# A change to a kernel

A Trainium2 kernel in Tile. Each change is traced through the code before it is run; then its result is given, and at the end why.

## The inputs

The reference program's inputs, by name, type and shape:

~~~text
x: float32 [2, 2048, 512]
cond_1024: float32 [2, 512]
L0_cond_Wm: float32 [512, 3072]
L0_cond_bm: float32 [3072]
L0_cond_Lam_re: float32 [128]
L0_cond_Lam_im: float32 [128]
L0_cond_B_re: float32 [128, 512]
L0_cond_B_im: float32 [128, 512]
L0_cond_C_re: float32 [512, 128]
L0_cond_C_im: float32 [512, 128]
L0_cond_D_diag: float32 [512]
L0_cond_log_step: float32 [128]
L0_cond_Wc: float32 [512, 1024]
L0_cond_bc: float32 [1024]
L0_cond_W1: float32 [512, 2048]
L0_cond_b1: float32 [2048]
L0_cond_W2: float32 [2048, 512]
L0_cond_b2: float32 [512]
L1_cond_ln_g: float32 [512]
L1_cond_ln_b: float32 [512]
L1_cond_Wg: float32 [512, 512]
L1_cond_bg: float32 [512]
L1_cond_Wb: float32 [512, 512]
L1_cond_bb: float32 [512]
L1_cond_Wqkv: float32 [1536, 512]
L1_cond_bqkv: float32 [1536]
L1_cond_Wp: float32 [512, 512]
L1_cond_bp: float32 [512]
L1_cond_W1: float32 [2048, 512]
L1_cond_b1: float32 [2048]
L1_cond_W2: float32 [512, 2048]
L1_cond_b2: float32 [512]
~~~

## The kernel

This version passes the check below. Parts that the changes do not touch are left out, as marked.

~~~python
from contextlib import ExitStack
import concourse.bass as bass
import concourse.tile as tile
from concourse import mybir
from concourse.masks import make_identity
from concourse._compat import with_exitstack
F32 = mybir.dt.float32
HALF = mybir.dt.float32r
I32 = mybir.dt.int32
AF = mybir.ActivationFunctionType
ALU = mybir.AluOpType
AX = mybir.AxisListType
PSUM = bass.MemoryType.PSUM
DRAM = bass.MemoryType.DRAM
P = 128
EPS = 1e-5
ROUND = 12582912.0
LOG2E = 1.4426950408889634
LN2_HI = 0.693359375
LN2_LO = -2.12194440e-4
TWO_OVER_PI = 0.6366197723675814
PIO2_1 = 1.5703125
PIO2_2 = 4.837512969970703125e-4
PIO2_3 = 7.54978995489188216e-8
N_MOD = 10
SHIFT_A, SCALE_A, GATE_A, SHIFT_F, SCALE_F, GATE_F, SCALE_C, SHIFT_C, GAMMA, BETA = range(N_MOD)
V_D, V_B1, V_B2, V_LNG, V_LNB, V_BQ, V_BK, V_BV, V_BP = 40, 44, 60, 64, 68, 72, 76, 80, 84
V_LRE, V_LIM, V_STEP = 88, 89, 90
N_VECS = 91
# ... lines 30 to 51 left out
):
    nc = tc.nc
    NB, L, D = x.shape
    KC = D // P
    CH = 512
    TT = CH // P
    NCH = L // CH
    FC = w1.shape[1] // P
    NH, HD = 16, 32
    NG = D // P
    NKT = L // P
    NQ = L // CH
    const = ctx.enter_context(tc.tile_pool(name="const", bufs=1))
    small = ctx.enter_context(tc.tile_pool(name="small", bufs=2))
    dpool = ctx.enter_context(tc.tile_pool(name="dpool", bufs=1, space=DRAM))
    vec = const.tile([P, N_VECS], F32, name="vec")
    nc.sync.dma_start(vec, vecs)
    cond = const.tile([P, KC, NB], F32, name="cond")
    nc.sync.dma_start(cond, condT.rearrange("(k p) b -> p k b", p=P))
    ident = const.tile([P, P], F32, name="ident")
    make_identity(nc, ident)
    cond_q = const.tile([P, KC, 32], F32, name="cond_q")
    nc.gpsimd.memset(cond_q, 0.0)
    nc.gpsimd.tensor_copy(cond_q[:, :, :NB], cond)
    four = const.tile([P, NB], F32, name="four")
    mod = const.tile([P, N_MOD, KC, NB], F32, name="mod")
    u_scale = const.tile([P, KC, NB], F32, name="u_scale")
    z_scale = const.tile([P, KC, NB], F32, name="z_scale")
    z_shift = const.tile([P, KC, NB], F32, name="z_shift")
    gate_b2 = const.tile([P, KC, NB], F32, name="gate_b2")
    r_scale = const.tile([P, KC, NB], F32, name="r_scale")
    r_shift = const.tile([P, KC, NB], F32, name="r_shift")
    s_scale = const.tile([P, KC, NB], F32, name="s_scale")
    s_shift = const.tile([P, KC, NB], F32, name="s_shift")
    x2 = [dpool.tile([L, D], F32, name=f"x2_{b}") for b in range(NB)]
    kd = [dpool.tile([2, D, L], F32, name=f"kd_{b}") for b in range(NB)]
    qd = [dpool.tile([2, D, L], F32, name=f"qd_{b}") for b in range(NB)]
    vd = [dpool.tile([L, D], F32, name=f"vd_{b}") for b in range(NB)]
    od = [dpool.tile([D, L], F32, name=f"od_{b}") for b in range(NB)]
    sd = [dpool.tile([NH, L], F32, name=f"sd_{b}") for b in range(NB)]
    invd = [dpool.tile([NH, L], F32, name=f"invd_{b}") for b in range(NB)]
    def per_feature(at):
        return vec[:, at : at + KC].unsqueeze(2).to_broadcast([P, KC, NB])
    def rsqrt(v, y, n):
        nc.vector.tensor_scalar(
            y.bitcast(I32), v.bitcast(I32), -0.5, float(0x5F3759DF), ALU.mult, ALU.add
        )
        for _ in range(3):
            a = small.tile([P, n], F32, name="rs_a", tag=f"rs_a{n}")
            nc.vector.tensor_mul(a, y, y)
            b = small.tile([P, n], F32, name="rs_b", tag=f"rs_b{n}")
            nc.vector.tensor_mul(b, a, v)
            c = small.tile([P, n], F32, name="rs_c", tag=f"rs_c{n}")
            nc.vector.tensor_scalar(c, b, -0.5, 1.5, ALU.mult, ALU.add)
            nc.vector.tensor_mul(y, y, c)
    def ln_stats(src, n, mean, rstd):
        mv = small.tile([P, n, 2], F32, name="ln_mv", tag=f"ln_mv{n}")
        for t in range(n):
            st = small.tile([P, 6], F32, name="ln_st", tag="ln_st", bufs=4)
            nc.vector.bn_stats(st, src[:, t, :])
            nc.vector.bn_aggr(mv[:, t, :], st)
        v = small.tile([P, n], F32, name="ln_v", tag=f"ln_v{n}")
        nc.vector.tensor_scalar(v, mv[:, :, 1], EPS, None, ALU.add)
        nc.vector.tensor_copy(mean, mv[:, :, 0])
        rsqrt(v, rstd, n)
    def normalise(dst, src, mean, rstd, t):
        nc.vector.tensor_scalar(
            dst, src, mean[:, t : t + 1], rstd[:, t : t + 1], ALU.subtract, ALU.mult
        )
    def to_features(dst, xn, scale, shift, b, k, psum, tag):
        pt = psum.tile([P, CH], F32, name="pt_tf", tag=tag)
        for t in range(TT):
            nc.tensor.transpose(pt[:, t * P : (t + 1) * P], xn[:, t, k * P : (k + 1) * P], ident)
        nc.scalar.activation(
            dst[:, k, :], pt, AF.Identity,
            bias=shift[:, k, b : b + 1], scale=scale[:, k, b : b + 1],
        )
    def halves(hi, lo, psum, bias):
        nc.scalar.activation(hi, psum, AF.Identity, bias=bias, scale=1.0)
        nc.vector.scalar_tensor_tensor(lo, psum, bias, hi.bitcast(F32), ALU.add, ALU.subtract)
    def along_rows(dst, cols, psum, tag):
        pt = psum.tile([P, CH], F32, name="pt_ar", tag=tag)
        for k in range(KC):
            nc.tensor.matmul(
                pt[:, k * P : (k + 1) * P], cols[k].to_broadcast([P, P]), ident,
                start=True, stop=True,
            )
        nc.scalar.copy(dst, pt)
    ctx.enter_context(tc.manual_schedule())
    early, late = ExitStack(), ExitStack()
    xnp = late.enter_context(tc.tile_pool(name="xnp", bufs=1))
    xlate = late.enter_context(tc.tile_pool(name="xlate", bufs=1))
    wlate = late.enter_context(tc.tile_pool(name="wlate", bufs=1))
    work1 = late.enter_context(tc.tile_pool(name="work", bufs=2))
    banks = [late.enter_context(tc.tile_pool(name="ps_a", bufs=1, space=PSUM))]
    banks.append(early.enter_context(tc.tile_pool(name="ps_b", bufs=1, space=PSUM)))
    ps1 = early.enter_context(tc.tile_pool(name="ps", bufs=2, space=PSUM, side="right"))
    xpool = early.enter_context(tc.tile_pool(name="xpool", bufs=1, side="right"))
    wts = early.enter_context(tc.tile_pool(name="wts", bufs=1, side="right"))
    s5c = early.enter_context(tc.tile_pool(name="s5c", bufs=1, side="right"))
    gates = early.enter_context(tc.tile_pool(name="gates", bufs=1, side="right"))
    feat = early.enter_context(tc.tile_pool(name="feat", bufs=1, side="right"))
    s5w = early.enter_context(tc.tile_pool(name="s5w", bufs=1, side="right"))
    class Banks:
        def tile(self, shape, dtype, name, tag=None):
            banks.append(banks.pop(0))
            return banks[-1].tile(shape, dtype, name=name, tag="ps")
    ones = Banks()
    order = [(b, c) for b in range(NB) for c in range(NCH)]
    index = {bc: i for i, bc in enumerate(order)}
    xt, xns, fts = {}, {}, {}
    def load_x(b, c):
        i = index[b, c] % 3
        xt[b, c] = (xlate if i == 1 else xpool).tile([P, TT, D], F32, name=f"x_{b}_{c}", tag=f"x{i}")
        nc.sync.dma_start(
            xt[b, c], x[b, c * CH : (c + 1) * CH, :].rearrange("(t p) d -> p t d", p=P)
        )
    sources = [(w_mod, 512 * i) for i in range(6)] + [(w_c, 0), (w_c, 512), (w_gT, 0), (w_bT, 0)]
    wms = {}
    def load_mod(m, pool, tag):
        src, at = sources[m]
        wms[m] = pool.tile([P, KC, D], F32, name=f"wm{m}", tag=tag)
        nc.sync.dma_start(wms[m], src[:, at : at + D].rearrange("(k p) f -> p k f", p=P))
    def modulate(pm, *ms, first=0):
        for i, m in enumerate(ms, first):
            w = wms.pop(m)
            pq = ps1.tile([P, D], F32, name="pq", tag="ph")
# ... lines 179 to 182 left out
            quarters = work1.tile([P, D], F32, name="quarters", tag="hid", bufs=3)
# ... lines 184 to 187 left out
    def modulated(pm, *ms):
        for i, m in enumerate(ms):
            at = slice(i * KC * NB, (i + 1) * KC * NB)
            nc.vector.tensor_tensor(
                mod[:, m], pm[:, at].rearrange("p (k b) -> p k b", b=NB), per_feature(4 * m), ALU.add
            )
# ... lines 194 to 196 left out
    br = s5w.tile([P, D], F32, name="br", tag="m2")
    bi = s5w.tile([P, D], F32, name="bi", tag="m3")
    c2_re = s5c.tile([P, D], F32, name="c2_re")
    c2_im = s5c.tile([P, D], F32, name="c2_im")
# ... lines 201 to 208 left out
    w1_sb = wts.tile([P, KC, FC * P], F32, name="w1_sb")
    w2_sb = wts.tile([P, FC, D], F32, name="w2_sb")
# ... lines 211 to 215 left out
    def col(name):
        return s5c.tile([P, 1], F32, name=name)
    def ts(dst, a, s1, s2, op0, op1=None):
        if op1 is None:
            nc.vector.tensor_scalar(dst, a, s1, None, op0)
        else:
            nc.vector.tensor_scalar(dst, a, s1, s2, op0, op1)
    def stt(dst, a, s, b, op0, op1):
        nc.vector.scalar_tensor_tensor(dst, a, s, b, op0, op1)
    def poly(dst, r, cs):
        ts(dst, r, cs[-1], None, ALU.mult)
        for c in reversed(cs[1:-1]):
            stt(dst, dst, c, r, ALU.add, ALU.mult)
        ts(dst, dst, cs[0], None, ALU.add)
    def exp_full(dst, a, n):
        q, k, r = col(f"{n}q"), col(f"{n}k"), col(f"{n}r")
        ts(q, a, 88.0, -87.0, ALU.min, ALU.max)
        ts(k, q, LOG2E, ROUND, ALU.mult, ALU.add)
        ts(k, k, ROUND, None, ALU.subtract)
        stt(r, k, -LN2_HI, q, ALU.mult, ALU.add)
        stt(r, k, -LN2_LO, r, ALU.mult, ALU.add)
        poly(dst, r, [1.0, 1.0, 1 / 2, 1 / 6, 1 / 24, 1 / 120, 1 / 720, 1 / 5040])
        e = s5c.tile([P, 1], I32, name=f"{n}e")
        ts(e, k, 127.0, 8388608.0, ALU.add, ALU.mult)
        nc.vector.tensor_mul(dst, dst, e.bitcast(F32))
# ... lines 241 to 258 left out
    half, odd, turn, sign, even = col("half"), col("odd"), col("turn"), col("sign"), col("even")
    ts(half, qk, 0.5, -0.25, ALU.mult, ALU.add)
    ts(half, half, ROUND, ROUND, ALU.add, ALU.subtract)
    stt(odd, half, -2.0, qk, ALU.mult, ALU.add)
    ts(turn, half, 0.5, -0.25, ALU.mult, ALU.add)
    ts(turn, turn, ROUND, ROUND, ALU.add, ALU.subtract)
    stt(sign, turn, -2.0, half, ALU.mult, ALU.add)
    ts(sign, sign, -2.0, 1.0, ALU.mult, ALU.add)
    ts(even, odd, -1.0, 1.0, ALU.mult, ALU.add)
    t_re = s5c.tile([P, CH], F32, name="t_re")
    t_im = s5c.tile([P, CH], F32, name="t_im")
# ... lines 270 to 278 left out
    def phases():
        n = 1
        ta = s5w.tile([P, CH], F32, name="ta", tag="m0")
        tb = s5w.tile([P, CH], F32, name="tb", tag="m1")
        while n < CH:
            neg = s5c.tile([P, 1], F32, name="neg")
# ... lines 285 to 306 left out
    bT_re = s5c.tile([P, KC, P], F32, name="bT_re")
    bT_im = s5c.tile([P, KC, P], F32, name="bT_im")
    bb_re = s5w.tile([P, D], F32, name="bb_re", tag="m4")
    bb_im = s5w.tile([P, D], F32, name="bb_im", tag="m5")
# ... lines 311 to 313 left out
    stt(bb_im, bi, k_re, bb_im, ALU.mult, ALU.add)
    nc.gpsimd.tensor_scalar(c2_re, c2_re, 2.0, None, ALU.mult)
    nc.gpsimd.tensor_scalar(c2_im, c2_im, -2.0, None, ALU.mult)
    gate, last, bus, hs, pos, hids = {}, {}, {}, {}, {}, {}
    def gate_row(b, name, cols):
        g = gates.tile([P, D], F32, name=f"{name}_{b}", tag=name)
        along_rows(g, [cols[:, k, b : b + 1] for k in range(KC)], ones, None)
        gate[b, name] = g
    def normalised(b, c):
        xc = xt[b, c]
        mean = small.tile([P, TT], F32, name="mean")
        rstd = small.tile([P, TT], F32, name="rstd")
        ln_stats(xc, TT, mean, rstd)
        xn = xnp.tile([P, TT, D], F32, name="xn")
        for t in range(TT):
            normalise(xn[:, t, :], xc[:, t, :], mean, rstd, t)
        xns[b, c] = xn
    def features(b, c, k, scale, shift, tag):
        if k == 0:
            fts[b, c] = (wlate if tag == "hT" else feat).tile([P, KC, CH], F32, name="fT", tag=tag)
        to_features(fts[b, c], xns[b, c], scale, shift, b, k, ones, None)
    def tag_of(b, c):
        return f"f{index[b, c] % 2}"
    def s5_features(b, c, k):
        features(b, c, k, u_scale, mod[:, SHIFT_A], tag_of(b, c))
    def s5_in(b, c):
        uT = fts.pop((b, c))
        bu = []
        for w in (bT_re, bT_im):
            pu = ones.tile([P, CH], F32, name="pu")
            for k in range(KC):
                nc.tensor.matmul(pu, w[:, k, :], uT[:, k, :], start=k == 0, stop=k == KC - 1)
            bu.append(pu)
        bus[b, c] = bu
    def s5_turn(b, c):
        bu = bus.pop((b, c))
        m = [s5w.tile([P, CH], F32, name=f"m{i}") for i in range(6)]
        nc.vector.tensor_mul(m[0], bu[0], t_re)
        nc.vector.tensor_mul(m[3], bu[0], t_im)
        nc.vector.tensor_mul(m[1], bu[1], t_im)
        nc.vector.tensor_mul(m[2], bu[1], t_re)
        nc.vector.tensor_add(m[0], m[0], m[1])
        nc.gpsimd.tensor_tensor(m[2], m[2], m[3], ALU.subtract)
        bus[b, c] = m
    def s5_scan(b, c):
        m = bus.pop((b, c))
        d = decay.to_broadcast([P, CH])
        for src, dst, i in ((0, 1, 0), (2, 3, 1)):
            first = 0.0 if c == 0 else last[b, i]
            nc.vector.tensor_tensor_scan(m[dst], d, m[src], first, ALU.mult, ALU.add)
        h_re, h_im = m[0], m[4]
        nc.vector.tensor_mul(m[0], m[1], t_re)
        nc.gpsimd.tensor_mul(m[4], m[1], t_im)
        nc.vector.tensor_mul(m[2], m[3], t_im)
        nc.gpsimd.tensor_mul(m[5], m[3], t_re)
        nc.vector.tensor_sub(h_re, m[0], m[2])
        nc.gpsimd.tensor_tensor(h_im, m[4], m[5], ALU.add)
        for i, h in enumerate((h_re, h_im)):
            keep = small.tile([P, 1], F32, name=f"last{i}")
            nc.vector.tensor_copy(keep, h[:, CH - 1 : CH])
            last[b, i] = keep
        hs[b, c] = h_re, h_im
    def s5_direct(b, c, tiles=range(TT)):
        xc, xn = xt[b, c], xns[b, c]
        for t in tiles:
            nc.gpsimd.tensor_tensor(xn[:, t, :], xn[:, t, :], gate[b, "r_scale"], ALU.mult)
            nc.gpsimd.tensor_tensor(xc[:, t, :], xc[:, t, :], gate[b, "r_shift"], ALU.add)
            nc.gpsimd.tensor_tensor(xc[:, t, :], xc[:, t, :], xn[:, t, :], ALU.add)
    def s5_out(b, c, t):
        xc = xt[b, c]
        h_re, h_im = hs[b, c]
        cols = slice(t * P, (t + 1) * P)
        pa = ones.tile([P, CH], F32, name="pa")
        nc.tensor.matmul(pa, h_re[:, cols], c2_re, start=True, stop=False)
        nc.tensor.matmul(pa, h_im[:, cols], c2_im, start=False, stop=True)
        g = work1.tile([P, D], F32, name="gated")
        nc.vector.tensor_mul(g, pa, gate[b, "gate_a"])
        nc.gpsimd.tensor_tensor(xc[:, t, :], xc[:, t, :], g, ALU.add)
    def ff_norm(b, c):
        normalised(b, c)
        for t in range(TT):
            nc.gpsimd.tensor_tensor(xt[b, c][:, t, :], xt[b, c][:, t, :], gate[b, "gb2"], ALU.add)
    def ff_features(b, c, k):
        features(b, c, k, z_scale, z_shift, tag_of(b, c))
    def ff_first(b, c, f):
        ph = ps1.tile([P, CH], F32, name="ph")
        for k in range(KC):
            nc.tensor.matmul(
                ph, w1_sb[:, k, f * P : (f + 1) * P], fts[b, c][:, k, :], start=k == 0, stop=k == KC - 1
            )
        hids[f] = work1.tile([P, CH], F32, name="hid", bufs=3)
        nc.scalar.activation(
            hids[f], ph, AF.Gelu_apprx_tanh, bias=vec[:, V_B1 + f : V_B1 + f + 1], scale=1.0
        )
    def ff_second(b, c, f):
        if f == 0:
            pos[b, c] = ps1.tile([P, TT, D], F32, name="po", bufs=1)
        hid = hids.pop(f)
        for t in range(TT):
            nc.tensor.matmul(
                pos[b, c][:, t, :], hid[:, t * P : (t + 1) * P], w2_sb[:, f, :],
                start=f == 0, stop=f == FC - 1,
            )
    def ff_out(b, c):
        xc, po = xt[b, c], pos.pop((b, c))
        for t in range(TT):
            g = work1.tile([P, D], F32, name="gated")
            nc.vector.tensor_mul(g, po[:, t, :], gate[b, "gate_f"])
            nc.gpsimd.tensor_tensor(xc[:, t, :], xc[:, t, :], g, ALU.add)
    def at_norm(b, c):
        normalised(b, c)
        xc = xt.pop((b, c))
        for t in range(TT):
            nc.gpsimd.tensor_tensor(xc[:, t, :], xc[:, t, :], bp_row, ALU.add)
        nc.sync.dma_start(x2[b][c * CH : (c + 1) * CH, :].rearrange("(t p) d -> p t d", p=P), xc)
    def at_features(b, c, k):
        features(b, c, k, s_scale, s_shift, "hT")
    def at_heads(b, c, i):
        w, bias, dst = ((wk, V_BK, kd[b]), (wq, V_BQ, qd[b]))[i // KC]
        g, hT = i % KC, fts[b, c]
        at = slice(c * CH, (c + 1) * CH)
        pk = ones.tile([P, CH], F32, name="pk")
        for k in range(KC):
            nc.tensor.matmul(
                pk, w[:, k, g * P : (g + 1) * P], hT[:, k, :], start=k == 0, stop=k == KC - 1
            )
        hi = work1.tile([P, CH], HALF, name="hi")
        lo = work1.tile([P, CH], HALF, name="lo", bufs=1)
        halves(hi, lo, pk, vec[:, bias + g : bias + g + 1])
        nc.sync.dma_start(dst[0, g * P : (g + 1) * P, at], hi.bitcast(F32))
        nc.sync.dma_start(dst[1, g * P : (g + 1) * P, at], lo.bitcast(F32))
    def at_values(b, c, t):
        pv = ones.tile([P, CH], F32, name="pv")
        for k in range(KC):
            nc.tensor.matmul(
                pv, fts[b, c][:, k, t * P : (t + 1) * P], wv[:, k, :], start=k == 0, stop=k == KC - 1
            )
        vt = work1.tile([P, D], F32, name="vt", tag="gated")
        nc.vector.tensor_add(vt, pv, bv_row)
        nc.sync.dma_start(vd[b][c * CH + t * P : c * CH + (t + 1) * P, :], vt)
    def s5_gates(b):
        gate_row(b, "r_scale", r_scale)
        gate_row(b, "r_shift", r_shift)
        gate_row(b, "gate_a", mod[:, GATE_A])
    start = order[0]
    spare = ps1.tile([P, TT, D], F32, name="spare", tag="po", bufs=1)
    modulate(spare[:, 0], SHIFT_A, SCALE_A)
    for dst, src in ((bT_re, bb_re), (bT_im, bb_im)):
        pb = ones.tile([P, CH], F32, name="pb")
        for k in range(KC):
            nc.tensor.transpose(pb[:, k * P : (k + 1) * P], src[:, k * P : (k + 1) * P], ident)
        nc.scalar.copy(dst.rearrange("p k q -> p (k q)"), pb)
    modulate(spare[:, 1], GATE_A)
    normalised(*start)
# ... lines 468 to 487 left out
    tmp = small.tile([P, KC, NB], F32, name="zs")
# ... lines 489 to 501 left out
    load_mod(9, wlate, "hT")
    load_x(*order[1])
    wkqv = []
    for name, src in (("wk", w_kT), ("wq", w_qT), ("wv", w_vT)):
        w = wlate.tile([P, KC, D], F32, name=name)
        nc.sync.dma_start(w, src.rearrange("(k p) f -> p k f", p=P))
        wkqv.append(w)
    wk, wq, wv = wkqv
    bv_row = wlate.tile([P, D], F32, name="bv_row")
    bp_row = wlate.tile([P, D], F32, name="bp_row")
    def rest_of_mod():
        pm = ones.tile([P, 2 * KC * NB], F32, name="pm")
        modulate(pm, GAMMA, BETA)
        modulated(pm, GAMMA, BETA)
        nc.vector.tensor_mul(s_scale, mod[:, GAMMA], per_feature(V_LNG))
        nc.vector.tensor_mul(s_shift, mod[:, GAMMA], per_feature(V_LNB))
        nc.vector.tensor_add(s_shift, s_shift, mod[:, BETA])
    def rows_of_biases():
        along_rows(bv_row, [vec[:, V_BV + k : V_BV + k + 1] for k in range(KC)], ones, None)
        along_rows(bp_row, [vec[:, V_BP + k : V_BP + k + 1] for k in range(KC)], ones, None)
    for i, now in enumerate(order):
        due = {(f, h): [] for f in range(FC + 1) for h in range(2)}
        ahead = order[i + 1] if i + 1 < len(order) else None
        behind = order[i - 1] if i else None
        def quarters_from(f, what, chunk):
            for k in range(KC):
                due[f + k // 2, k % 2].append((what, *chunk, k))
        if i == 0:
            due[1, 1].append((rest_of_mod,))
            due[2, 1].append((rows_of_biases,))
        if behind:
            due[0, 1].append((at_norm, *behind))
            quarters_from(2, at_features, behind)
            for j in range(2 * KC):
                due[4 + j, 1].append((at_heads, *behind, j))
            for t in range(TT):
                if ahead:
                    due[12 + t, 1].append((at_values, *behind, t))
        if ahead:
            if ahead[1] == 0:
                due[3, 0].append((s5_gates, ahead[0]))
                due[3, 1].append((gate_row, ahead[0], "gb2", gate_b2))
            due[3, 1].append((normalised, *ahead))
            quarters_from(5, s5_features, ahead)
            due[7, 1].append((s5_in, *ahead))
            due[7, 1].append((s5_turn, *ahead))
            due[8, 1].append((s5_scan, *ahead))
            due[8, 1].append((s5_direct, *ahead))
            quarters_from(10, s5_out, ahead)
            due[12, 0].append((ff_norm, *ahead))
            quarters_from(14, ff_features, ahead)
        if i + 2 < len(order):
            due[3, 1].append((load_x, *order[i + 2]))
        def run_due(at):
            for what, *args in due[at]:
                what(*args)
        for f in range(FC):
            ff_first(*now, f)
            run_due((f, 0))
            if f:
                ff_second(*now, f - 1)
            run_due((f, 1))
        ff_second(*now, FC - 1)
        ff_out(*now)
        if ahead and ahead[0] != now[0]:
            gate_row(ahead[0], "gate_f", mod[:, GATE_F])
    early.close()
    banks.pop(1 if banks[0].name == "ps_a" else 0)
    left = []
    for chunk in order[-2:]:
        for t in range(TT):
            left.append((at_values, *chunk, t))
    for j in range(2 * KC):
        left.insert(TT + j, (at_heads, *order[-1], j))
    for k in range(KC):
        left.insert(TT + k, (at_features, *order[-1], k))
    NX = 10
    NY = NKT - NX
    YW = NY * P // 2
    kpools = [ctx.enter_context(tc.tile_pool(name="kpool0", bufs=2, side="right"))]
    qpool = ctx.enter_context(tc.tile_pool(name="qpool", bufs=4, side="right"))
    ring = ctx.enter_context(tc.tile_pool(name="ring", bufs=21, side="right"))
    rows_r = ctx.enter_context(tc.tile_pool(name="rows_r", bufs=2, side="right"))
    ps = ctx.enter_context(tc.tile_pool(name="ps2", bufs=1, space=PSUM, side="right"))
    dsum = ctx.enter_context(tc.tile_pool(name="dsum", bufs=3, space=DRAM))
    ISQ = 1.0 / float(D) ** 0.5
    NPAIR = NH // 2
# ... lines 589 to 593 left out
    for n, (b, p, _) in enumerate(blocks):
        if (b, p) not in pairs:
            pairs.append((b, p))
            opens.append(n)
    pair_of = [pairs.index((b, p)) for b, p, _ in blocks]
    kst, qst, shifts, runs, tops = {}, {}, {}, {}, {}
    kept, probs, outs, ends = {}, {}, {}, {}
    def load_k(i):
        b, p = pairs[i]
        for e in range(2):
            f = slice(HD * (2 * p + e), HD * (2 * p + e + 1))
            ks = kpools[i % 2].tile([P, L], HALF, name="ks")
            for r in range(4):
                nc.sync.dma_start(ks[32 * r : 32 * r + 32, :].bitcast(F32), kd[b][r % 2, f, :])
            kst[i, e] = ks
    def load_q(n):
        b, p, c = blocks[n]
        qs = qpool.tile([P, 2, CH], HALF, name="qs")
        for e in range(2):
            f = slice(HD * (2 * p + e), HD * (2 * p + e + 1))
            for i in range(4):
                at = slice(32 * i, 32 * i + 32)
                nc.sync.dma_start(qs[at, e, :].bitcast(F32), qd[b][i // 2, f, c * CH : (c + 1) * CH])
        qst[n] = qs
    def load_v(i):
        b, p = pairs[i]
        for e in range(2):
            f = slice(HD * (2 * p + e), HD * (2 * p + e + 1))
            nc.sync.dma_start(vst[i % 2][:, :, 2 * e, :], vd[b][:, f].rearrange("(t p) d -> p t d", p=P))
    def raw_scores(n, kt):
        s = ps.tile([P, 2, CH], F32, name="s", bufs=2)
        for e in range(2):
            nc.tensor.matmul(
                s[:, e, :], kst[pair_of[n], e][:, kt * P : (kt + 1) * P], qst[n][:, e, :],
                start=True, stop=True,
            )
        return s
    def keep(n, kt):
        s = raw_scores(n, kt)
        x = ring.tile([P, 2, CH], F32, name="x")
        nc.scalar.copy(x, s)
        kept[n, kt] = x
        if kt == 1:
            runs[n] = rows_r.tile([P, 2, CH], F32, name="run")
        if kt > 0:
            nc.vector.tensor_tensor(runs[n], s, kept[n, 0] if kt == 1 else runs[n], ALU.max)
    def across(n, e, t):
        if (e, t) == (0, 0):
            tops[n] = small.tile([P, 2 * TT, 2], F32, name="top", bufs=3)
        m = ps.tile([P, 2, CH], F32, name="m")
        for i in range(2):
            k = NX * P + i * YW
            nc.tensor.matmul(
                m[:, i, :YW], qst[n][:, e, t * P : (t + 1) * P], kst[pair_of[n], e][:, k : k + YW],
                start=True, stop=True,
            )
        j = e * TT + t
        nc.vector.tensor_reduce(tops[n][:, j, 0:1], m[:, :, :YW], AX.XY, ALU.max, negate=True)
    def turn_run(n, e):
        pt = ps.tile([P, TT, P], F32, name="pt_run", tag="pt")
        for t in range(TT):
            nc.tensor.transpose(pt[:, t, :], runs[n][:, e, t * P : (t + 1) * P], ident)
        nc.vector.tensor_reduce(tops[n][:, e * TT : (e + 1) * TT, 1], pt, AX.X, ALU.max, negate=True)
        if e == 1:
            neg = small.tile([P, 2 * TT], F32, name="neg", bufs=3)
            nc.vector.tensor_reduce(neg, tops[n], AX.X, ALU.min)
            tops[n] = neg
            runs.pop(n)
    def spread(n):
        pt = ps.tile([P, CH], F32, name="pt_neg", tag="pt")
        nc.tensor.transpose(pt[: 2 * TT, :P], tops.pop(n), ident)
        row = small.tile([2 * TT, P], F32, name="neg_row")
        nc.scalar.copy(row, pt[: 2 * TT, :P])
        flat = dsum.tile([1, 2 * CH], F32, name="flat")
        nc.sync.dma_start(flat.rearrange("o (t p) -> (o t) p", p=P), row)
        shift = rows.tile([P, 2, CH], F32, name="shift")
        nc.sync.dma_start(shift.rearrange("p e q -> p (e q)"), flat.to_broadcast([P, 2 * CH]))
        shifts[n] = shift
    def take_off(n, kt):
        x = kept[n, kt]
        nc.gpsimd.tensor_tensor(x, x, shifts[n], ALU.add)
    def make(n, kt):
        s = raw_scores(n, kt)
        x = ppool.tile([P, 2, CH], F32, name="pT")
        nc.vector.tensor_tensor(x, s, shifts[n], ALU.add)
        kept[n, kt] = x
    def exponentials(n, kt):
        x = kept.pop((n, kt))
        nc.scalar.activation(x, x, AF.Exp)
        probs[n, kt] = x
    def weighted(n, kt, first, final):
        if first:
            outs[n] = ps_o.tile([P, CH], F32, name="o")
        x = probs.pop((n, kt))
        v = vst[pair_of[n] % 2]
        for e in range(2):
# ... lines 690 to 693 left out
        if final:
            b, p, c = blocks[n]
            raw = work.tile([P, CH], F32, name="raw")
            nc.scalar.copy(raw, outs.pop(n))
            cols = slice(c * CH, (c + 1) * CH)
            for e in range(2):
                j = 2 * p + e
                nc.sync.dma_start(sd[b][j : j + 1, cols], raw[32 + 32 * e : 33 + 32 * e, :])
            for e in range(2):
                j = 2 * p + e
                if n == len(blocks) - 1:
                    dst = ends["o"][1][64 + HD * e : 64 + HD * e + HD, 1, :]
                else:
                    dst = od[b][HD * j : HD * j + HD, cols]
                nc.sync.dma_start(dst, raw[96 * e : 96 * e + 32, :])
    held, ending = {}, {}
    def last_rows(b):
        g_row = rows.tile([P, D], F32, name="g_row", bufs=1)
        along_rows(g_row, [s_scale[:, k, b : b + 1] for k in range(KC)], ps, "pt")
        t_row = rows.tile([P, D], F32, name="t_row", bufs=1)
        along_rows(t_row, [s_shift[:, k, b : b + 1] for k in range(KC)], ps, "pt")
        ending[b] = g_row, t_row
    def fetch_sums(b, c, heads=slice(0, NH), width=64):
        src = sd[b][heads, c * CH : (c + 1) * CH].rearrange("h (s i) -> h s i", i=width)
        sm = small.tile([P, 64], F32, name="sm")
        rows_used = src.shape[0] * src.shape[1]
        nc.sync.dma_start(sm[:rows_used, :width], src)
        held[b, c, "sm"] = sm[:rows_used, :width]
    def invert(b, c, heads=slice(0, NH), width=64):
        sm = held.pop((b, c, "sm"))
        nc.vector.reciprocal(sm, sm)
        nc.sync.dma_start(invd[b][heads, c * CH : (c + 1) * CH].rearrange("h (s i) -> h s i", i=width), sm)
    def fetch(b, qt):
        at = slice(qt * P, (qt + 1) * P)
        o4 = work.tile([P, NG, P], F32, name="o4")
        nc.sync.dma_start(o4, od[b][:, at].rearrange("(g r) q -> r g q", r=P))
        by = work.tile([P, NG, P], F32, name="by")
        heads = invd[b][:, at].rearrange("(g j) q -> j g q", j=4)
        for j in range(4):
            nc.sync.dma_start(
                by[32 * j : 32 * j + 32, :, :], heads[j : j + 1, :, :].to_broadcast([32, NG, P])
            )
        xr = work.tile([P, D], F32, name="xr", bufs=3)
        nc.sync.dma_start(xr, x2[b][at, :])
        held[b, qt] = o4, by, xr
    def divide(b, qt):
        o4, by, xr = held[b, qt]
        nc.gpsimd.tensor_tensor(o4, o4, by, ALU.mult)
        held[b, qt] = o4, xr
    def project(b, qt, groups=tuple(range(NG))):
        o4, h, *py = held[b, qt]
        if py:
            py = py[0]
        elif len(groups) == NG:
            py = ps.tile([P, 2, CH], F32, name="py2", tag="m")[:, 0, :]
        else:
            py = ps.tile([P, CH], F32, name="py", tag="pt")
        for g in groups:
            nc.tensor.matmul(py, o4[:, g, :], wp[:, g, :], start=g == 0, stop=g == NG - 1)
        held[b, qt] = o4, h, py
        if groups[-1] == NG - 1:
            held[b, qt] = h, moments(h, py)
    def moments(h, py):
        nc.vector.tensor_add(h, py, h)
        st = small.tile([P, 6], F32, name="st3")
        nc.vector.bn_stats(st, h)
        mv = small.tile([P, 2], F32, name="mv3", bufs=4)
        nc.vector.bn_aggr(mv, st)
        return mv
    def deviation(b, qt):
        h, mv = held[b, qt]
        w = ps.tile([P, 3], F32, name="dev", tag="pt")
        v, c = w[:, 0:1], w[:, 1:2]
        half = small.tile([P, 1], F32, name="half3")
        y = small.tile([P, 1], F32, name="scale3", bufs=3)
        nc.vector.tensor_scalar(v, mv[:, 1:2], EPS, None, ALU.add)
        nc.vector.tensor_scalar(half, v, -0.5, None, ALU.mult)
        nc.vector.tensor_scalar(
            y.bitcast(I32), v.bitcast(I32), -0.5, float(0x5F3759DF), ALU.mult, ALU.add
        )
        for _ in range(3):
            nc.vector.tensor_scalar(c, y, y, half, ALU.mult, ALU.mult)
            nc.vector.scalar_tensor_tensor(y, c, 1.5, y, ALU.add, ALU.mult)
        shift = small.tile([P, 1], F32, name="shift3", bufs=3)
        nc.vector.tensor_scalar(c, mv[:, 0:1], y, None, ALU.mult)
        nc.vector.tensor_scalar(shift, c, -1.0, None, ALU.mult)
        held[b, qt] = h, y, shift
    def last_norm(b, qt):
        h, scale, shift = held[b, qt]
        z = ps.tile([P, CH], F32, name="z", tag="pt")
        nc.scalar.activation(z, h, AF.Identity, bias=shift, scale=scale)
        y = work.tile([P, D], F32, name="y")
        nc.vector.tensor_tensor(y, z, ending[b][0], ALU.mult)
        held[b, qt] = h, y
    def close(b, qt):
        h, y = held.pop((b, qt))
        nc.gpsimd.tensor_tensor(h, h, ending[b][1], ALU.add)
        nc.gpsimd.tensor_tensor(y, y, h, ALU.add)
        nc.sync.dma_start(out[b, qt * P : (qt + 1) * P, :], y)
    LB, LC = NB - 1, NQ - 1
    def spare(name):
        return ring.tile([P, 2, CH], F32, name=name, tag="x")
    def end_fetch():
        cols = slice(LC * CH, (LC + 1) * CH)
        ends["o"] = [spare("o01"), spare("o23")]
        ends["by"] = [spare("by01"), spare("by23")]
        ends["h"] = [spare("h01"), spare("h23")]
        for g in range(NG - 1):
            nc.sync.dma_start(ends["o"][g // 2][:, g % 2, :], od[LB][g * P : g * P + P, cols])
            end_divisors(range(4 * g, 4 * g + 4))
        for t in range(TT):
            at = slice((LC * TT + t) * P, (LC * TT + t + 1) * P)
            nc.sync.dma_start(ends["h"][t // 2][:, t % 2, :], x2[LB][at, :])
    def end_fetch_more():
        cols = slice(LC * CH, (LC + 1) * CH)
        nc.sync.dma_start(ends["o"][1][: P // 2, 1, :], od[LB][D - P : D - P // 2, cols])
    def end_divisors(heads):
        cols = slice(LC * CH, (LC + 1) * CH)
        for j in heads:
            at = slice(HD * (j % 4), HD * (j % 4) + HD)
            nc.sync.dma_start(
                ends["by"][j // 8][at, j // 4 % 2, :], invd[LB][j : j + 1, cols].to_broadcast([HD, CH])
            )
    def end_divide(g):
        o, by = ends["o"][g // 2][:, g % 2, :], ends["by"][g // 2][:, g % 2, :]
        nc.gpsimd.tensor_tensor(o, o, by, ALU.mult)
    def end_project(groups):
        if "py" not in ends:
            ends["py"] = [ps.tile([P, 2, CH], F32, name="py4", tag="s", bufs=2) for _ in range(2)]
        for t in range(TT):
            for g in groups:
                nc.tensor.matmul(
                    ends["py"][t // 2][:, t % 2, :], ends["o"][g // 2][:, g % 2, t * P : (t + 1) * P],
                    wp[:, g, :], start=g == 0, stop=g == NG - 1,
                )
    def end_last():
        late = slice(NH - 4, NH)
        fetch_sums(LB, LC, late, 32)
        invert(LB, LC, late, 32)
        end_divisors(range(NH - 4, NH))
        o, by = ends["o"][1][:, 1, :], ends["by"][1][:, 1, :]
        nc.vector.tensor_tensor(o, o, by, ALU.mult)
        end_project([NG - 1])
        g_row, t_row = ending[LB]
        mv = small.tile([P, TT, 2], F32, name="mv4")
        for t in range(TT):
            h, py = ends["h"][t // 2][:, t % 2, :], ends["py"][t // 2][:, t % 2, :]
            nc.vector.tensor_add(h, py, h)
            st = small.tile([P, 6], F32, name="st3")
            nc.vector.bn_stats(st, h)
            nc.vector.bn_aggr(mv[:, t, :], st)
        v = small.tile([P, TT], F32, name="v4")
        scale = small.tile([P, TT], F32, name="scale4")
        shift = small.tile([P, TT], F32, name="shift4")
        nc.vector.tensor_scalar(v, mv[:, :, 1], EPS, None, ALU.add)
        rsqrt(v, scale, TT)
        nc.vector.scalar_tensor_tensor(shift, mv[:, :, 0], -1.0, scale, ALU.mult, ALU.mult)
        for t in range(TT):
            qt = LC * TT + t
            h = ends["h"][t // 2][:, t % 2, :]
            y = ends["o"][t // 2][:, t % 2, :]
            nc.scalar.activation(y, h, AF.Identity, bias=shift[:, t : t + 1], scale=scale[:, t : t + 1])
            nc.gpsimd.tensor_tensor(h, h, t_row, ALU.add)
            nc.vector.tensor_tensor(y, y, g_row, ALU.mult)
            nc.vector.tensor_tensor(y, y, h, ALU.add)
            nc.sync.dma_start(out[LB, qt * P : (qt + 1) * P, :], y)
    AHEAD = 15
    NP = 8
    twice = (3, 7)
    keeps, m = [], 0
    for i in range(NP):
        w = 2 if i in twice else 1
        keeps.append(list(range(m, m + w)))
        m += w
    uses, kx, ky = [], 0, NX
    for i in range(NP):
        if (i + AHEAD) % NP in twice:
            uses.append([kx, kx + 1])
            kx += 2
        else:
            uses.append([kx, ky])
            kx += 1
            ky += 1
    assert m == NX and kx == NX and ky == NKT
    due = {}
    def after(j, what, *args):
        due.setdefault(j, []).append((what, args))
    N = len(blocks)
    FIRST = -AHEAD - 8
    OPEN = -4
    for i, n in enumerate(opens):
        free = NP * (max(m for m in range(N) if pair_of[m] == i - 2) + 1) if i > 1 else FIRST
        after(max(free, NP * n - AHEAD - 12), load_k, i)
        after(max(OPEN, NP * n - 9), load_v, i)
    for n in range(N):
        after(max(FIRST + 1 + n, NP * n - AHEAD - 6), load_q, n)
        after(NP * n - AHEAD + NP + 1, turn_run, n, 0)
        after(NP * n - AHEAD + NP + 3, turn_run, n, 1)
        after(NP * n - AHEAD + NP + 4, spread, n)
    for b in range(NB):
        for c in range(NQ):
            j = NP * (blocks.index((b, NPAIR - 1, c)) + 1) + 1
            if (b, c) == (LB, LC):
                most = slice(0, NH - 4)
                j = NP * (N - 1) - 2
                after(j - 3, fetch_sums, b, c, most)
                after(j - 1, invert, b, c, most)
                after(j + 1, end_fetch)
                after(NP * (N - 1) + 3, end_fetch_more)
                for g in range(NG - 1):
                    after(j + 5 + g, end_divide, g)
                after(NP * N + 2, end_project, list(range(NG - 1)))
                after(NP * N + 20, end_last)
                continue
            after(j, fetch_sums, b, c)
            after(j + 2, invert, b, c)
            if c == 0:
                after(j + 2, last_rows, b) if b == LB else after(NP * (NPAIR * NQ * (b + 1) + 2), last_rows, b)
            for t in range(TT):
                qt = c * TT + t
                if b == LB:
                    k = j + 3 + 2 * t
                    after(k + 3, project, b, qt)
                else:
                    k = NP * (NPAIR * NQ * (b + 1) + 2 + 3 * qt // 2) + 3
                    for g in range(NG):
                        after(k + 3 + g, project, b, qt, (g,))
                last = k + 3 if b == LB else k + 6
                after(k, fetch, b, qt)
                after(k + 2, divide, b, qt)
                after(last + 1, deviation, b, qt)
                after(last + 2, last_norm, b, qt)
                after(last + 3, close, b, qt)
    def run_due(j):
        for what, args in due.pop(j, ()):
            what(*args)
    def block_at(j):
        n, i = divmod(j, NP)
        return (n, i) if 0 <= n < N else (None, i)
    for j in range(FIRST, NP * N + 2):
        if j == OPEN:
            assert not left
            late.close()
            fixed = ctx.enter_context(tc.tile_pool(name="fixed", bufs=1))
            kpools.append(ctx.enter_context(tc.tile_pool(name="kpool1", bufs=2)))
            ppool = ctx.enter_context(tc.tile_pool(name="ppool", bufs=2))
            rows = ctx.enter_context(tc.tile_pool(name="rows", bufs=2))
            work = ctx.enter_context(tc.tile_pool(name="work2", bufs=2))
            ps_o = ctx.enter_context(tc.tile_pool(name="ps_o", bufs=1, space=PSUM))
            vst = [fixed.tile([P, NKT, 3, HD], F32, name=f"v{i}") for i in range(2)]
            for v in vst:
                nc.gpsimd.memset(v[:, :, 1, :], 1.0)
            wp = fixed.tile([P, KC, D], F32, name="wp")
        if j == 2:
            nc.sync.dma_start(wp, w_pT.rearrange("(k p) f -> p k f", p=P))
        if j == NP:
            nc.gpsimd.tensor_scalar(wp, wp, ISQ, None, ALU.mult)
        run_due(j)
        n, i = block_at(j + AHEAD)
        todo = list(keeps[i]) if n is not None else []
        now, k = block_at(j)
        if now is not None and uses[k][1] >= NX:
# ... lines 956 to 960 left out
        for kt in todo:
            keep(n, kt)
        if j == -AHEAD - 1:
            at_norm(*order[-1])
            pieces = TT
        elif -AHEAD <= j < -AHEAD + 2:
            pieces = 2
        elif j >= -AHEAD + 2:
            pieces = -(-len(left) // (OPEN - j)) if j < OPEN else 0
        else:
            pieces = 0
        for _ in range(pieces):
            what, *args = left.pop(0)
            what(*args)
        if now is not None:
            exponentials(now, uses[k][1])
        n, i = block_at(j + 1)
        if n is not None:
            for kt in uses[i]:
                if kt < NX:
                    take_off(n, kt)
        n, i = block_at(j - 1)
        if n is not None:
            for h, kt in enumerate(uses[i]):
                weighted(n, kt, i == 0 and h == 0, i == NP - 1 and h == 1)
    for j in sorted(due):
        run_due(j)
def kernel(**inputs):
    import numpy as np
# ... lines 990 to 993 left out
    def cols(v):
        return v.reshape(-1, P).T
    wqkv = a[o + "Wqkv"].reshape(16, 32, 3, 512)
    bqkv = a[o + "bqkv"].reshape(16, 32, 3)
# ... lines 998 to 1024 left out
    feeds = {f"in_{k}": np.ascontiguousarray(v) for k, v in feeds.items()}
    nc = bacc.Bacc("TRN2", target_bir_lowering=False, num_devices=1)
    args = [
        nc.dram_tensor(k, v.shape, mybir.dt.from_np(v.dtype), kind="ExternalInput").ap()
        for k, v in feeds.items()
    ]
    args.append(nc.dram_tensor("out_0", a["x"].shape, F32, kind="ExternalOutput").ap())
    with tile.TileContext(nc) as tc:
        tile_s5_block_then_sln_attention(tc, *args)
    return run_bass_kernel_spmd(nc, [feeds], core_ids=[0]).results[0]["out_0"]
~~~

## The check

Each version is built for the chip and then run in the instruction-level simulator with its race detector on. The run must end, and the outputs must be finite and agree with the reference within bounds. A version can fail by a data race, a semaphore race, a deadlock, NaN or inf, wrong values, a read of memory that it has not written, or a refusal by the build. The simulator fills memory that was never written with NaN and refuses most reads of bytes that still belong to an earlier tile. Tile gives a tile its slot at its first write; tiles of one tag take their slots in the order in which the code first writes them, while other ready work may be reordered; a deadlock over slots is found when the kernel is built.

## Change 1, to the kernel above

~~~diff
--- before.py
+++ after.py
@@ -442,14 +442,18 @@
         halves(hi, lo, pk, vec[:, bias + g : bias + g + 1])
         nc.sync.dma_start(dst[0, g * P : (g + 1) * P, at], hi.bitcast(F32))
         nc.sync.dma_start(dst[1, g * P : (g + 1) * P, at], lo.bitcast(F32))
-    def at_values(b, c, t):
+    def at_values(b, c, t, beside_norm=False):
         pv = ones.tile([P, CH], F32, name="pv")
         for k in range(KC):
             nc.tensor.matmul(
                 pv, fts[b, c][:, k, t * P : (t + 1) * P], wv[:, k, :], start=k == 0, stop=k == KC - 1
             )
         vt = work1.tile([P, D], F32, name="vt", tag="gated")
-        nc.vector.tensor_add(vt, pv, bv_row)
+        if beside_norm:
+            nc.scalar.copy(vt, pv)
+            nc.gpsimd.tensor_tensor(vt, vt, bv_row, ALU.add)
+        else:
+            nc.vector.tensor_add(vt, pv, bv_row)
         nc.sync.dma_start(vd[b][c * CH + t * P : c * CH + (t + 1) * P, :], vt)
     def s5_gates(b):
         gate_row(b, "r_scale", r_scale)
@@ -570,7 +574,7 @@
     left = []
     for chunk in order[-2:]:
         for t in range(TT):
-            left.append((at_values, *chunk, t))
+            left.append((at_values, *chunk, t, chunk != order[-1]))
     for j in range(2 * KC):
         left.insert(TT + j, (at_heads, *order[-1], j))
     for k in range(KC):
@@ -751,44 +755,47 @@
         for g in groups:
             nc.tensor.matmul(py, o4[:, g, :], wp[:, g, :], start=g == 0, stop=g == NG - 1)
         held[b, qt] = o4, h, py
-        if groups[-1] == NG - 1:
-            held[b, qt] = h, moments(h, py)
-    def moments(h, py):
+    def moments(b, qt):
+        o4, h, py = held[b, qt]
         nc.vector.tensor_add(h, py, h)
         st = small.tile([P, 6], F32, name="st3")
         nc.vector.bn_stats(st, h)
         mv = small.tile([P, 2], F32, name="mv3", bufs=4)
         nc.vector.bn_aggr(mv, st)
-        return mv
-    def deviation(b, qt):
-        h, mv = held[b, qt]
-        w = ps.tile([P, 3], F32, name="dev", tag="pt")
-        v, c = w[:, 0:1], w[:, 1:2]
-        half = small.tile([P, 1], F32, name="half3")
-        y = small.tile([P, 1], F32, name="scale3", bufs=3)
-        nc.vector.tensor_scalar(v, mv[:, 1:2], EPS, None, ALU.add)
-        nc.vector.tensor_scalar(half, v, -0.5, None, ALU.mult)
-        nc.vector.tensor_scalar(
-            y.bitcast(I32), v.bitcast(I32), -0.5, float(0x5F3759DF), ALU.mult, ALU.add
-        )
-        for _ in range(3):
+        ht = o4.rearrange("p g q -> p (g q)")
+        nc.gpsimd.tensor_tensor(ht, h, ending[b][1], ALU.add)
+        held[b, qt] = h, ht, mv
+    def deviation(b, qt, part):
+        h, ht, mv, *w = held[b, qt]
+        if part == 0:
+            dev = ps.tile([P, 3], F32, name="dev", tag="pt")
+            half = small.tile([P, 1], F32, name="half3")
+            y = small.tile([P, 1], F32, name="scale3", bufs=3)
+            v = dev[:, 0:1]
+            nc.vector.tensor_scalar(v, mv[:, 1:2], EPS, None, ALU.add)
+            nc.vector.tensor_scalar(half, v, -0.5, None, ALU.mult)
+            nc.vector.tensor_scalar(
+                y.bitcast(I32), v.bitcast(I32), -0.5, float(0x5F3759DF), ALU.mult, ALU.add
+            )
+        else:
+            dev, half, y = w
+        c = dev[:, 1:2]
+        for _ in range(1 + part):
             nc.vector.tensor_scalar(c, y, y, half, ALU.mult, ALU.mult)
             nc.vector.scalar_tensor_tensor(y, c, 1.5, y, ALU.add, ALU.mult)
-        shift = small.tile([P, 1], F32, name="shift3", bufs=3)
-        nc.vector.tensor_scalar(c, mv[:, 0:1], y, None, ALU.mult)
-        nc.vector.tensor_scalar(shift, c, -1.0, None, ALU.mult)
-        held[b, qt] = h, y, shift
+        if part == 0:
+            held[b, qt] = h, ht, mv, dev, half, y
+        else:
+            shift = small.tile([P, 1], F32, name="shift3", bufs=3)
+            nc.vector.tensor_scalar(c, mv[:, 0:1], y, None, ALU.mult)
+            nc.vector.tensor_scalar(shift, c, -1.0, None, ALU.mult)
+            held[b, qt] = h, ht, y, shift
     def last_norm(b, qt):
-        h, scale, shift = held[b, qt]
-        z = ps.tile([P, CH], F32, name="z", tag="pt")
-        nc.scalar.activation(z, h, AF.Identity, bias=shift, scale=scale)
+        h, ht, scale, shift = held.pop((b, qt))
         y = work.tile([P, D], F32, name="y")
-        nc.vector.tensor_tensor(y, z, ending[b][0], ALU.mult)
-        held[b, qt] = h, y
-    def close(b, qt):
-        h, y = held.pop((b, qt))
-        nc.gpsimd.tensor_tensor(h, h, ending[b][1], ALU.add)
-        nc.gpsimd.tensor_tensor(y, y, h, ALU.add)
+        nc.scalar.activation(y, h, AF.Identity, bias=shift, scale=scale)
+        nc.gpsimd.tensor_tensor(y, y, ending[b][0], ALU.mult)
+        nc.gpsimd.tensor_tensor(y, y, ht, ALU.add)
         nc.sync.dma_start(out[b, qt * P : (qt + 1) * P, :], y)
     LB, LC = NB - 1, NQ - 1
     def spare(name):
@@ -878,13 +885,15 @@
     due = {}
     def after(j, what, *args):
         due.setdefault(j, []).append((what, args))
+    def closing(j, what, *args):
+        due.setdefault(j + 0.5, []).append((what, args))
     N = len(blocks)
     FIRST = -AHEAD - 8
     OPEN = -4
     for i, n in enumerate(opens):
         free = NP * (max(m for m in range(N) if pair_of[m] == i - 2) + 1) if i > 1 else FIRST
-        after(max(free, NP * n - AHEAD - 12), load_k, i)
-        after(max(OPEN, NP * n - 9), load_v, i)
+        after(max(free, NP * n - AHEAD - 7) if i > 1 else max(FIRST, NP * n - AHEAD - 7), load_k, i)
+        after(max(OPEN + 2, NP * n - 9), load_v, i)
     for n in range(N):
         after(max(FIRST + 1 + n, NP * n - AHEAD - 6), load_q, n)
         after(NP * n - AHEAD + NP + 1, turn_run, n, 0)
@@ -914,16 +923,18 @@
                 if b == LB:
                     k = j + 3 + 2 * t
                     after(k + 3, project, b, qt)
+                    after(k + 3, moments, b, qt)
                 else:
                     k = NP * (NPAIR * NQ * (b + 1) + 2 + 3 * qt // 2) + 3
                     for g in range(NG):
                         after(k + 3 + g, project, b, qt, (g,))
+                    closing(k + 6, moments, b, qt)
                 last = k + 3 if b == LB else k + 6
                 after(k, fetch, b, qt)
                 after(k + 2, divide, b, qt)
-                after(last + 1, deviation, b, qt)
-                after(last + 2, last_norm, b, qt)
-                after(last + 3, close, b, qt)
+                closing(last + 1, deviation, b, qt, 0)
+                closing(last + 2, deviation, b, qt, 1)
+                after(last + 4, last_norm, b, qt)
     def run_due(j):
         for what, args in due.pop(j, ()):
             what(*args)
@@ -974,6 +985,7 @@
             what(*args)
         if now is not None:
             exponentials(now, uses[k][1])
+        run_due(j + 0.5)
         n, i = block_at(j + 1)
         if n is not None:
             for kt in uses[i]:
~~~

### Trace

1. Hunks in order.
 - `at_values` gains `beside_norm`: ScalarE copies `pv` to `vt`, then GpSimd adds `bv_row`.
 - `left` passes `chunk != order[-1]` as that flag.
 - `project` no longer calls `moments`. `moments(b, qt)` now also writes `ht`, a view of `o4`, on GpSimd.
 - `deviation` splits into parts 0 and 1. `dev` (pool `ps`, tag "pt", one slot) is kept between them.
 - `last_norm` writes `y` in SBUF and absorbs `close`.
 - `closing` adds keys j + 0.5, and the main loop runs them after `exponentials`.
 - `load_k` moves to 8n-22 and `load_v` to at least OPEN+2.
 - The final block moves `last_norm` to last+4.

2. `at_values` is called as `(b, c, t, True)` for `order[-2]`. The inserts at index TT leave those four entries first. `nc.scalar.copy(vt, pv)` reads PSUM on ScalarE, which may do so. The GpSimd add has `vt` and `bv_row`, both SBUF, so the no-PSUM rule for GpSimd holds. `bv_row` was filled by `rows_of_biases` at i == 0. `vt` is written before it is read, and the DMA follows the add. Nothing is wrong here.

3. Sizes come from the asserts. `keeps` holds 6·1 + 2·2 = 10 = NX. `ky` ends at 10 + 6 = 16 = NKT, so L = 2048 and NQ = 4. NP is 8, AHEAD 15, NPAIR 8.

4. `load_k`: for i = 0, max(-23, -22) = -22. The first `keep` for n = 0 is at j = -15, so the load is issued first. For later i, 8n-22 precedes the first keep at 8n-15, and `free` still bounds it. `kpools[1]` exists from j = -4. Is pair 1 loaded before that? A pair holding four blocks gives n = 4 and j = 10; the lines that form `blocks` are left out, so this rests on that order. `load_v` for i = 0 runs at -2, after the memset at -4 and before `weighted` at 1. Both moves are harmless.

5. Is the arithmetic of `deviation` intact? Part 0 runs one Newton step and part 1 two, three in all as before. The tuples match: `moments` stores (h, ht, mv), part 0 stores six items, part 1 unpacks `*w` as `dev, half, y`, then stores four, and `last_norm` pops four. `project` stores (o4, h, py), which `moments` unpacks. Within the key k+3, `project` was appended before `moments`. The values are right.

6. `ending[b][1]` is read earlier now. For LB, `last_rows` is at j+2 of c = 0 and the first `moments` at j+6. For other b, `last_rows` is at 8(32(b+1)+2) and the first `moments` at that plus 9.5. The row is written in time.

7. Does the longer life of `o4` fit its slots? `work` is the pool "work2" with `bufs=2`, and `o4 = work.tile([P, NG, P], ...)` uses its own tag. Formerly its last reader was the matmul in `project`, for b == LB at k+3. Now `ht = o4.rearrange(...)` is written at `moments` and read by `nc.gpsimd.tensor_tensor(y, y, ht, ALU.add)` in `last_norm`. For b == LB, last+4 = k+7.

8. Run LB, c = 0, with J = j and `k = j + 3 + 2 * t`.
 - t=0: fetch J+3, divide J+5, project and moments J+6, deviation J+7.5 and J+8.5, `last_norm` J+10.
 - t=1: fetch J+5, divide J+7, `last_norm` J+12.
 - t=2: fetch J+7, divide J+9, `last_norm` J+14.
 The t=2 fetch is the third `o4`. Both slots are taken, by t=0 until J+10 and t=1 until J+12.

9. Is that only a stall? The DMA into the third `o4` waits for the `last_norm` of t=0, whose final add is on GpSimd at J+10. At J+9 GpSimd has `nc.gpsimd.tensor_tensor(o4, o4, by, ALU.mult)` for t=2, which needs that DMA. The code is under `tc.manual_schedule()`, so GpSimd's order is taken as the written one; the PSUM page of the Trainium skill states that its queue is strict FIFO. The circle is: fetch(2) waits for the GpSimd add of t=0, that add stands behind divide(2), and divide(2) waits for fetch(2). No line releases `o4` of t=0 sooner, as `ht` is the same tile. This is a slot cycle.

10. Other b: k steps by 8 or 16, and `last_norm` is at k+10. The fetch for qt+2 is at k+24, so two slots serve. The cycle belongs to the LB spacing alone.

11. The kept `dev` on tag "pt" is another question. Its other tiles come from `turn_run` at 8n-6 and 8n-4, `spread` at 8n-3, `last_rows`, and the non-LB `project`. For non-LB, k is 3 mod 8, so `py` lives from residue 6 to 1.5 and `dev` from 2.5 to 3.5. `turn_run` falls on residues 2 and 4 and `spread` on 5, all outside.

12. For LB, J is 1 mod 8. The `dev` windows are 0.5–1.5, 2.5–3.5, 4.5–5.5 and 6.5–7.5. The third, t=2, contains residue 5. With idx the block's index, k = 8(idx+2), and `spread(idx+3)` runs at 8(idx+2)+5. The (LB, LC) schedule treats its block as the last, so the smallest idx among the other three is at most N-4, which makes idx+3 ≤ N-1, and that `spread` exists. Its transpose needs the single "pt" slot while `dev` still waits for part 1 at the half step. At that j, `uses[5]` has an entry ≥ NX, so the guarded block is entered. If it calls `make`, as its guard suggests, a VectorE add that reads a later matmul stands before part 1, which closes a second cycle. Lines 956 to 960 are left out, so this one is less firm than step 9.

13. `xr` has three slots. The fetch of t=3 is at J+9 and the release of t=0 comes with ScalarE's activation at J+10. That is later in the code too, but step 9 already settles the matter without it.

14. Engines and memory in the new `last_norm`: ScalarE writes SBUF `y`, and GpSimd takes `y`, `ending[b][0]` and `ht`, all SBUF. `dev` stays with VectorE. The half-integer keys are popped by `run_due(j + 0.5)` or by the sorted tail. No operand is illegal.

15. Weighing: values, operands and first writes hold up. The two-slot `o4`, now held until k+7 with fetches two steps apart, locks on every schedule that keeps GpSimd's written order. The "pt" overlap with `spread` points the same way, less firmly. The forecast is a deadlock over slots, found when the kernel is built.

Verdict before the run: it deadlocks (chance of passing: 4 in 100).

### Result

The version deadlocked.

~~~text
DeadlockException: Deadlock detected!
Tile o4_19951 (needed by I-19952, InstDMACopy from kernel.py::733) is waiting for a slot of tag 'o4' (without tag= or offset=, a tile's tag is its name) of pool 'work2' (bufs=2); all of that tag's slots are held by o4_19822, o4_19885.
If the tiles on a line above must be live at the same time, raise bufs= for their tag or give some of them another tag.
  line 1044, in kernel: with tile.TileContext(nc) as tc:
~~~

## Trying a fix

Step 9 found this fault. The message's o4_19951 is the third `o4`, asked for by I-19952, a DMA in `fetch`; o4_19822 and o4_19885 fill tag 'o4' (bufs=2 in 'work2'), kept by `ht`. Step 12's `dev` overlap and step 13's `xr` overlap are mended in the same patch.

~~~diff
--- before.py
+++ after.py
@@ -763,11 +763,11 @@
         mv = small.tile([P, 2], F32, name="mv3", bufs=4)
         nc.vector.bn_aggr(mv, st)
-        ht = o4.rearrange("p g q -> p (g q)")
+        ht = work.tile([P, D], F32, name="ht")
         nc.gpsimd.tensor_tensor(ht, h, ending[b][1], ALU.add)
         held[b, qt] = h, ht, mv
     def deviation(b, qt, part):
         h, ht, mv, *w = held[b, qt]
+        dev = ps.tile([P, 3], F32, name="dev", tag="pt")
         if part == 0:
-            dev = ps.tile([P, 3], F32, name="dev", tag="pt")
             half = small.tile([P, 1], F32, name="half3")
             y = small.tile([P, 1], F32, name="scale3", bufs=3)
@@ -779,5 +779,5 @@
             )
         else:
-            dev, half, y = w
+            half, y = w
         c = dev[:, 1:2]
         for _ in range(1 + part):
@@ -785,5 +785,5 @@
             nc.vector.scalar_tensor_tensor(y, c, 1.5, y, ALU.add, ALU.mult)
         if part == 0:
-            held[b, qt] = h, ht, mv, dev, half, y
+            held[b, qt] = h, ht, mv, half, y
         else:
             shift = small.tile([P, 1], F32, name="shift3", bufs=3)
@@ -793,9 +793,8 @@
     def last_norm(b, qt):
         h, ht, scale, shift = held.pop((b, qt))
-        y = work.tile([P, D], F32, name="y")
-        nc.scalar.activation(y, h, AF.Identity, bias=shift, scale=scale)
-        nc.gpsimd.tensor_tensor(y, y, ending[b][0], ALU.mult)
-        nc.gpsimd.tensor_tensor(y, y, ht, ALU.add)
-        nc.sync.dma_start(out[b, qt * P : (qt + 1) * P, :], y)
+        nc.scalar.activation(h, h, AF.Identity, bias=shift, scale=scale)
+        nc.gpsimd.tensor_tensor(h, h, ending[b][0], ALU.mult)
+        nc.gpsimd.tensor_tensor(ht, ht, h, ALU.add)
+        nc.sync.dma_start(out[b, qt * P : (qt + 1) * P, :], ht)
     LB, LC = NB - 1, NQ - 1
     def spare(name):
@@ -935,5 +934,5 @@
                 closing(last + 1, deviation, b, qt, 0)
                 closing(last + 2, deviation, b, qt, 1)
-                after(last + 4, last_norm, b, qt)
+                after(last + 3, last_norm, b, qt)
     def run_due(j):
         for what, args in due.pop(j, ()):
~~~

`o4` again ends at `project`. `ht` replaces `y` at equal size and lives from k+3 to k+6, so two slots serve a spacing of two. `last_norm` at k+6 precedes the fetch that reuses its `xr`, since it is appended first. Each part of `deviation` takes its own `dev`, so `spread` no longer meets a held slot. Space does not grow. The in-place activation must wait for GpSimd's read of `h`. The remaining risk is an order in the left-out lines. Chance of passing: 85 in 100.

The patched version passed the check.

The run confirms that no slot cycle is left and the outputs agree with the reference; the patched version was not run on a chip. The patch cures the fault. The own `dev` per part and `last + 3` were not tested alone. It gives up the change's extra step before `last_norm`, and the activation now waits for GpSimd's read of `h`. "lives from k+3 to k+6" holds for LB only: for other b, `ht` lives from k+6.5 to k+9.

## Why change 1 failed

The rule is that a waiting tile cannot get a slot whose release stands behind its own consumer. It comes from the message and the written order, with the PSUM page's strict FIFO for GpSimd. Before the change the last reader of `o4` was the matmul in `project`, for b == LB at k+3. For t=0 that is J+6, ahead of the third fetch at J+7, so two slots were enough.

On a chip. The build stops while the instructions are being ordered, so no program exists and nothing reaches a chip.

The trace in hindsight. The forecast was right. Steps 8 and 9 decided it, and both hold. That the message's tiles are those of LB is inferred from the spacings of steps 8 and 10, since it prints neither b nor t.

Step 4's pair 1 at j = 10 rests on the left-out lines that form `blocks`. Step 11 lists `last_rows` but never places it among the residues. Step 12, the "pt" overlap of `dev` with `spread`, rests on left-out lines and was not run as a separate fault. The patched version lacks it, since no `dev` is kept between the parts. Step 13's doubt over `xr` stays unsettled: the patched version moves `last_norm` to last+3, which removes the overlap without testing it.

To carry over. When a change reuses a pooled tile as scratch for a later stage under a manual schedule, recompute the step of its last reader for every spacing of the loop, and check that the release is not written behind work that needs the tile due to take that slot, whether on the same in-order engine or through a chain of waits that leads back to it.
